# A change to a kernel

A Trainium2 kernel in Tile for eight cores. Each change is traced through the code before it is run; then its result is given, and at the end why.

## The inputs

From the reference program:

~~~python
kernel_name = 'mk_vit_tower_d1_tok_img512_r4_4118a8'
~~~

The reference program's inputs, by name, type and shape, before any split over the cores:

~~~text
x: bfloat16 [64, 3, 176, 208]
L0_tok_W: bfloat16 [128, 768]
L0_tok_b: bfloat16 [128]
L0_tok_cls_token: bfloat16 [1, 1, 128]
L0_tok_pos_emb: bfloat16 [1, 144, 1]
L0_attn_Wq: bfloat16 [128, 128]
L0_attn_Wk: bfloat16 [128, 128]
L0_attn_Wv: bfloat16 [128, 128]
L0_attn_Wb: bfloat16 [8, 128]
L0_attn_mixing: bfloat16 [8, 128]
L0_attn_Wd: bfloat16 [128, 128]
L0_attn_bd: bfloat16 [128]
L0_ffn_gate_w: bfloat16 [16, 128]
L0_ffn_expert_bias: bfloat16 [16]
L0_ffn_shared_gate_up: bfloat16 [256, 128]
L0_ffn_shared_down: bfloat16 [128, 128]
L0_ffn_expert_gate_up: bfloat16 [16, 256, 128]
L0_ffn_expert_down: bfloat16 [16, 128, 128]
~~~

## The kernel

This version passes the check below. Lines that stand in the diff are not repeated here, as marked.

~~~python
import concourse.bass as bass
import concourse.tile as tile
from concourse import mybir
BF = mybir.dt.bfloat16
HF = mybir.dt.float16
F32 = mybir.dt.float32
AF = mybir.ActivationFunctionType
ALU = mybir.AluOpType
NB = 8
L = 144
NT = NB * L
D = 128
NE = 16
SHIFT = 48.0
def input_shard_spec():
    return {"x": (("core_a", "core_b", "hbm"), None, None, None)}
def kernel(tc, ins, outs):
    nc = tc.nc
    ins = {k: v[:] for k, v in ins.items()}
# ... lines 20 to 62 stand in the diff
        edn = ins["L0_ffn_expert_down"].rearrange("e d f -> (e d) f")
        nc.sync.dma_start_transpose(out=WguT[:, NE], in_=ins["L0_ffn_shared_gate_up"])
        nc.sync.dma_start_transpose(out=WdnT[:, NE], in_=ins["L0_ffn_shared_down"])
# ... lines 66 to 122 stand in the diff
            DVE.tensor_copy(out=wqT[:], in_=pq_[:, 0:3])
            wvb = cp.tile([128, 136], BF, name="wvb")
            DVE.tensor_copy(out=wvb[:, 0:128], in_=pq_[:, 2])
# ... lines 126 to 183 stand in the diff
                ACT.activation(out=wex[:], in_=pvt[:, :, 128:136], func=AF.Exp, scale=0.25)
# ... lines 185 to 194 stand in the diff
                wexr = wk.tile([128, 8], F32, name="wexr")
                ACT.activation(out=wexr[:], in_=pvr[:, 128:136], func=AF.Exp, scale=0.25)
                for j in range(4):
                    b = pk_ * 4 + j
# ... lines 199 to 322 stand in the diff
            (recv,) = cc.sems
            inc = cc.remote_dma_broadcast_einops(every[:], mine, remote_sem=recv, repeat="R p f -> S p R f")
            cc.wait_inc(recv, inc, acquire=[every[:]])
        ofl = out.rearrange("b n d -> (b n) d")
        for r in range(8):
            nc.sync.dma_start(out=ofl[r * NT:(r + 1) * NT].rearrange("(c p j) d -> p c (j d)", c=3, j=3),
                              in_=every[:, r].rearrange("p (c f) -> p c f", c=3))
~~~

## The check

Each version is built for the chip and then run in the instruction-level simulator with its race detector on. The run must end, and the outputs must be finite and agree with the reference within bounds. A version can fail by a data race, a semaphore race, a deadlock, NaN or inf, wrong values, a read of memory that it has not written, or a refusal by the build. The simulator fills memory that was never written with NaN and refuses most reads of bytes that still belong to an earlier tile. Tile gives a tile its slot at its first write; tiles of one tag take their slots in the order in which the code first writes them, while other ready work may be reordered; a deadlock over slots is found when the kernel is built.

## Change 1, to the kernel above

~~~diff
--- before.py
+++ after.py
@@ -20,43 +20,47 @@
     out = outs[0][:]
     x = ins["x"]
     PE, ACT, DVE, POOL = nc.tensor, nc.scalar, nc.vector, nc.gpsimd
+    def toks(ap, c, j):
+        return ap[:, 384 * c:384 * c + 384].rearrange("p (a j) -> p j a", j=3)[:, j]
     with tc.sbuf_pool(name="const", bufs=1) as cp, \
          tc.sbuf_pool(name="big", bufs=1) as big, \
          tc.sbuf_pool(name="work", bufs=2) as wk, \
          tc.tile_pool(name="dram", bufs=1, space=bass.MemoryType.DRAM) as dr:
+        ACT.preload_act_table_set("natural_log_exp_and_others")
+        ident = cp.tile([128, 128], BF, name="ident")
+        DVE.memset(ident[:], 0.0)
+        POOL.affine_select(out=ident[:], in_=ident[:], pattern=[[-1, 128]], compare_op=ALU.not_equal,
+                           fill=1.0, base=0, channel_multiplier=1)
         Wt = cp.tile([128, 784], BF, name="Wt")
         nc.sync.dma_start(out=Wt[:, 0:768], in_=ins["L0_tok_W"])
-        X = big.tile([128, 4, 11, 208], BF, name="X")
-        order = [0, 2, 1, 3]
-        engs = [nc.sync, nc.scalar]
+        X = big.tile([128, 2, 11, 416], BF, name="X")
+        engs = [ACT, nc.sync, POOL]
         k = 0
         for blk in range(2):
-            for half in range(2):
+            for j in range(4):
                 for c in range(3):
-                    for bb in range(2):
-                        engs[k % 2].dma_start(
-                            out=X[64 * half + 16 * c:64 * half + 16 * c + 16, blk * 2 + bb],
-                            in_=x[blk * 4 + half * 2 + bb, c].rearrange("(pw p1) w -> p1 pw w", p1=16))
-                        k += 1
+                    engs[k % 3].dma_start(
+                        out=X[32 * j + 8 * c:32 * j + 8 * c + 8, blk],
+                        in_=x[blk * 4 + j, c].rearrange("(pw p1h p1l) w -> p1h pw (p1l w)", p1h=8, p1l=2))
+                    k += 1
         wqkv = cp.tile([128, 3, 128], BF, name="wqkv")
+        wd = cp.tile([128, 128], BF, name="wd")
+        wsm = cp.tile([32, 128], BF, name="wsm")
+        vec = cp.tile([4, 128], BF, name="vec")
+        pos = cp.tile([1, L], BF, name="pos")
+        ebias = cp.tile([128, NE], BF, name="ebias")
+        nc.sync.dma_start(out=vec[0:1], in_=ins["L0_tok_b"].unsqueeze(0))
+        nc.sync.dma_start(out=vec[1:2], in_=ins["L0_tok_cls_token"][0])
+        nc.sync.dma_start(out=vec[2:3], in_=ins["L0_attn_bd"].unsqueeze(0))
+        nc.sync.dma_start(out=vec[3:4], in_=ins["L0_attn_bd"].unsqueeze(0))
         for i, n in enumerate(("L0_attn_Wq", "L0_attn_Wk", "L0_attn_Wv")):
-            nc.gpsimd.dma_start(out=wqkv[:, i], in_=ins[n])
-        wsm = cp.tile([32, 128], BF, name="wsm")
-        nc.gpsimd.dma_start(out=wsm[0:8], in_=ins["L0_attn_Wb"])
-        nc.gpsimd.dma_start(out=wsm[8:16], in_=ins["L0_attn_mixing"])
-        nc.gpsimd.dma_start(out=wsm[16:32], in_=ins["L0_ffn_gate_w"])
-        vec = cp.tile([4, 128], BF, name="vec")
-        nc.gpsimd.dma_start(out=vec[0:1], in_=ins["L0_tok_b"].unsqueeze(0))
-        nc.gpsimd.dma_start(out=vec[1:2], in_=ins["L0_tok_cls_token"][0])
-        nc.gpsimd.dma_start(out=vec[2:3], in_=ins["L0_attn_bd"].unsqueeze(0))
-        nc.gpsimd.dma_start(out=vec[3:4], in_=ins["L0_attn_bd"].unsqueeze(0))
-        wd = cp.tile([128, 128], BF, name="wd")
-        nc.gpsimd.dma_start(out=wd[:], in_=ins["L0_attn_Wd"])
-        pos = cp.tile([1, L], BF, name="pos")
-        nc.gpsimd.dma_start(out=pos[:], in_=ins["L0_tok_pos_emb"][0].rearrange("n o -> o n"))
-        ebias = cp.tile([128, NE], BF, name="ebias")
-        nc.gpsimd.dma_start(out=ebias[:], in_=ins["L0_ffn_expert_bias"].unsqueeze(0).partition_broadcast(128)
-                            if False else ins["L0_ffn_expert_bias"].unsqueeze(0).to_broadcast([128, NE]))
+            nc.sync.dma_start(out=wqkv[:, i], in_=ins[n])
+        nc.sync.dma_start(out=wsm[0:8], in_=ins["L0_attn_Wb"])
+        nc.sync.dma_start(out=wsm[8:16], in_=ins["L0_attn_mixing"])
+        nc.sync.dma_start(out=wsm[16:32], in_=ins["L0_ffn_gate_w"])
+        nc.sync.dma_start(out=wd[:], in_=ins["L0_attn_Wd"])
+        nc.sync.dma_start(out=pos[:], in_=ins["L0_tok_pos_emb"][0].rearrange("n o -> o n"))
+        nc.sync.dma_start(out=ebias[:], in_=ins["L0_ffn_expert_bias"].unsqueeze(0).to_broadcast([128, NE]))
         WguT = big.tile([128, NE + 1, 256], BF, name="WguT")
         WdnT = big.tile([128, NE + 1, 128], BF, name="WdnT")
         egu = ins["L0_ffn_expert_gate_up"].rearrange("e f d -> (e f) d")
@@ -66,57 +70,76 @@
         for i in range(4):
             nc.sync.dma_start_transpose(out=WguT[:, 4 * i:4 * i + 4].rearrange("p a b -> p (a b)"), in_=egu[1024 * i:1024 * i + 1024])
             nc.sync.dma_start_transpose(out=WdnT[:, 4 * i:4 * i + 4].rearrange("p a b -> p (a b)"), in_=edn[512 * i:512 * i + 512])
-        ident = cp.tile([128, 128], BF, name="ident")
-        POOL.memset(ident[:], 0.0)
-        POOL.affine_select(out=ident[:], in_=ident[:], pattern=[[-1, 128]], compare_op=ALU.not_equal,
-                           fill=1.0, base=0, channel_multiplier=1)
         IC = cp.tile([128, 2, 128], BF, name="IC")
         POOL.tensor_copy(out=IC[:, 0], in_=ident[:])
         POOL.tensor_scalar(out=IC[:, 1], in0=ident[:], scalar1=-1.0 / 128, scalar2=None, op0=ALU.add)
         ones = cp.tile([128, 128], BF, name="ones")
         POOL.memset(ones[:], 1.0 / 128)
-        one1 = cp.tile([1, 128], BF, name="one1")
+        one1 = cp.tile([1, L], BF, name="one1")
         POOL.memset(one1[:], 1.0)
         cst = cp.tile([128, 2], F32, name="cst")
         POOL.memset(cst[:, 0:1], 1e-5)
         POOL.memset(cst[:, 1:2], -SHIFT)
+        zini = cp.tile([1, 4, 32], BF, name="zini")
+        POOL.memset(zini[:], 1.0)
+        POOL.memset(zini[:, :, 0:8], 0.0)
+        Sel = cp.tile([128, 4, 2, 4, 32], BF, name="Sel")
+        DVE.tensor_copy(out=Sel[:].rearrange("p j g h i -> p j (g h) i"),
+                        in_=ident[:].rearrange("p (j r) -> p j r", j=4)[:, :, 0:8].unsqueeze(3).to_broadcast([128, 4, 8, 32]))
         hT = big.tile([128, NB, L], HF, name="hT")
         hTf = hT[:].rearrange("p b l -> p (b l)")
         xn = big.tile([128, NT + 16], HF, name="xn")
         POOL.memset(xn[:, NT:NT + 16], 0.0)
         kT = big.tile([128, NB, L], HF, name="kT")
         krem = big.tile([128, NB, 32], HF, name="krem")
-        POOL.memset(krem[:], 0.0)
-        vw = big.tile([128, NB, 8, 48], HF, name="vw")
-        vwr = big.tile([128, NB, 8, 48], HF, name="vwr")
-        POOL.memset(vwr[:], 0.0)
+        DVE.memset(krem[:].rearrange("p b s -> p (b s)").bitcast(mybir.dt.uint32), 0)
+        vw = big.tile([128, NB, 8, 32], HF, name="vw")
+        vwr = big.tile([128, NB, 8, 32], HF, name="vwr")
+        wz = big.tile([128, NB, 8, 8], HF, name="wz")
+        wzr = big.tile([128, NB, 8, 8], HF, name="wzr")
+        for t in (vw, vwr, wz, wzr):
+            DVE.memset(t[:].rearrange("p b h s -> p (b h s)").bitcast(mybir.dt.uint32), 0)
         ctxn = big.tile([128, 2, NT], HF, name="ctxn")
         x2 = big.tile([128, NT], HF, name="x2")
+        gts = {}
+        gdr = dr.tile([3, NE, 384], HF, name="gdr")
+        wbc = big.tile([128, 3, NE, 384], HF, name="wbc")
         with tc.psum_pool(name="ps", bufs=1) as ps:
-            wdp = cp.tile([128, 8, 32], BF, name="wdp")
-            POOL.memset(wdp[:], 0.0)
-            DVE.tensor_copy(out=wdp[:, :, 0:16], in_=wd[:].rearrange("p (h i) -> p h i", i=16))
-            pv_ = ps.tile([128, 4], BF, name="pv_", tag="mm", bufs=2)
+            def mm(shape, dt=F32):
+                return ps.tile(shape, dt, name="mm", tag="mm", bufs=2)
+            def sp():
+                return ps.tile([128, 2, 512], F32, name="S", tag="S", bufs=2)
+            Wp = cp.tile([128, 32, 128], BF, name="Wp")
+            Wr = cp.tile([128, 32, 4, 32], BF, name="Wr")
+            wsrc = Wt[:, 0:768].rearrange("d (p1h p1l p2 c) -> d (p1l p2) c p1h", p1h=8, p1l=2, p2=16)
+            for i, (j, fn) in enumerate(((0, DVE.tensor_copy), (1, ACT.copy), (2, POOL.tensor_copy), (3, DVE.tensor_copy))):
+                fn(out=Wr[:, :, j, 0:24].rearrange("d s (c p) -> d s c p", c=3), in_=wsrc)
+            for q in range(4):
+                pw_ = mm([128, 8, 128], BF)
+                for j in range(8):
+                    PE.transpose(pw_[:, j], Wr[:, q * 8 + j].rearrange("p r k -> p (r k)"), ident[:])
+                (DVE.tensor_copy if q % 2 == 0 else ACT.copy)(out=Wp[:, q * 8:q * 8 + 8], in_=pw_[:])
+            vcol = cp.tile([128, 4], F32, name="vcol")
+            pv_ = mm([128, 4], BF)
             PE.transpose(pv_[:, 0:4], vec[:], ident[0:4, 0:4])
-            vcol = cp.tile([128, 4], F32, name="vcol")
             DVE.tensor_copy(out=vcol[:], in_=pv_[:])
-            DVE.tensor_copy(out=wdp[:, 0, 16:17], in_=vcol[:, 2:3])
-            Wp = cp.tile([128, 16, 128], BF, name="Wp")
-            Wr = cp.tile([128, 16, 2, 64], BF, name="Wr")
-            POOL.memset(Wr[:], 0.0)
-            wsrc = Wt[:, 0:768].rearrange("d (p1 p2 c) -> d p2 c p1", p1=16, p2=16)
-            DVE.tensor_copy(out=Wr[:, :, 0, 0:48].rearrange("d p2 (c p1) -> d p2 c p1", c=3), in_=wsrc)
-            ACT.copy(out=Wr[:, :, 1, 0:48].rearrange("d p2 (c p1) -> d p2 c p1", c=3), in_=wsrc)
-            for q in range(2):
-                pw_ = ps.tile([128, 8, 128], BF, name="pw_", tag="mm", bufs=2)
-                for j in range(8):
-                    p2 = q * 8 + j
-                    PE.transpose(pw_[:, j], Wr[:, p2].rearrange("p r k -> p (r k)"), ident[:])
-                (DVE.tensor_copy if q == 0 else ACT.copy)(out=Wp[:, q * 8:q * 8 + 8], in_=pw_[:])
+            DVE.tensor_copy(out=hT[:, :, 0], in_=vcol[:, 1:2].to_broadcast([128, NB]))
+            def embed(blk):
+                st = [sp(), sp()]
+                for s in range(32):
+                    p1l, p2 = s // 16, s % 16
+                    for j in range(4):
+                        rhs = X[32 * j:32 * j + 24, blk].rearrange("p pw (l ph q) -> p l q pw ph", l=2, q=16)[:, p1l, p2]
+                        PE.matmul(st[j // 2][:, j % 2, 0:143], lhsT=Wp[32 * j:32 * j + 24, s], rhs=rhs,
+                                  start=(s == 0), stop=(s == 31), tile_position=(32 * j, 0))
+                for i in range(2):
+                    b0 = blk * 4 + i * 2
+                    ACT.activation(out=hT[:, b0:b0 + 2, 1:L], in_=st[i][:, :, 0:143], func=AF.Identity, bias=vcol[:, 0:1])
+            embed(0)
             wqT = cp.tile([128, 3, 128], BF, name="wqT")
             wsT = cp.tile([128, 32], F32, name="wsT")
             wsTb = cp.tile([128, 32], BF, name="wsTb")
-            pq_ = ps.tile([128, 4, 128], BF, name="pq_", tag="mm", bufs=2)
+            pq_ = mm([128, 4, 128], BF)
             for i in range(3):
                 PE.transpose(pq_[:, i], wqkv[:, i], ident[:])
             PE.transpose(pq_[:, 3, 0:32], wsm[:], ident[0:32, 0:32])
@@ -126,58 +149,47 @@
             DVE.tensor_copy(out=wvb[:, 128:136], in_=pq_[:, 3, 0:8])
             DVE.tensor_copy(out=wsT[:], in_=pq_[:, 3, 0:32])
             DVE.tensor_copy(out=wsTb[:], in_=pq_[:, 3, 0:32])
+            embed(1)
+            wdp = cp.tile([128, 8, 32], BF, name="wdp")
+            POOL.memset(wdp[:], 0.0)
             wdT = cp.tile([128, 2, 2, 128], HF, name="wdT")
-            pd_ = ps.tile([128, 2, 256], F32, name="pd_", tag="mm", bufs=2)
-            for g in range(2):
-                PE.matmul(pd_[:, g], lhsT=wdp[:, 4 * g:4 * g + 4].rearrange("p a b -> p (a b)"),
-                          rhs=IC[:].rearrange("p a b -> p (a b)"), start=True, stop=True)
-            DVE.tensor_copy(out=wdT[:].rearrange("p g c d -> p (g c d)"), in_=pd_[:].rearrange("p g c -> p (g c)"))
-            DVE.tensor_copy(out=hT[:, :, 0], in_=vcol[:, 1:2].to_broadcast([128, NB]))
-            pe_tiles = {}
-            for blk in range(2):
-                for half in range(2):
-                    pe_tiles[half] = ps.tile([128, 2, 143], F32, name="pe%d" % half, tag="S", bufs=2,
-                                             padded_shape=None) if False else ps.tile([128, 512], F32, name="pe%d" % half, tag="emb%d" % half, bufs=1)
-                for p2 in range(16):
-                    for half in range(2):
-                        src = X[64 * half:64 * half + 48, blk * 2:blk * 2 + 2]
-                        rhs = src.rearrange("p b pw (ph p2) -> p p2 b pw ph", p2=16)[:, p2]
-                        rhs = rhs.rearrange("p b pw ph -> p (b pw) ph")
-                        PE.matmul(pe_tiles[half][:, 0:286], lhsT=Wp[64 * half:64 * half + 48, p2], rhs=rhs,
-                                  start=(p2 == 0), stop=(p2 == 15))
-                for half in range(2):
-                    b0 = blk * 4 + half * 2
-                    ACT.activation(out=hT[:, b0:b0 + 2, 1:L], in_=pe_tiles[half][:, 0:286].rearrange("p (b n) -> p b n", b=2),
-                                   func=AF.Identity, bias=vcol[:, 0:1])
+            def wd_prep():
+                POOL.tensor_copy(out=wdp[:, :, 0:16], in_=wd[:].rearrange("p (h i) -> p h i", i=16))
+                POOL.tensor_copy(out=wdp[:, 0, 16:17], in_=vcol[:, 2:3])
+                pd_ = mm([128, 2, 256])
+                for g in range(2):
+                    PE.matmul(pd_[:, g], lhsT=wdp[:, 4 * g:4 * g + 4].rearrange("p a b -> p (a b)"),
+                              rhs=IC[:].rearrange("p a b -> p (a b)"), start=True, stop=True)
+                DVE.tensor_copy(out=wdT[:].rearrange("p g c d -> p (g c d)"), in_=pd_[:].rearrange("p g c -> p (g c)"))
             def layernorm(hc, dst):
                 sq = wk.tile([128, 288], BF, name="sq")
                 ACT.activation(out=sq[:], in_=hc, func=AF.Square)
-                var = ps.tile([128, 288], F32, name="var", tag="mm", bufs=2)
+                var = mm([128, 288])
                 PE.matmul(var[:], lhsT=ones[:], rhs=sq[:], start=True, stop=True)
                 rs = wk.tile([128, 288], F32, name="rs")
                 ACT.activation(out=rs[:], in_=var[:], func=AF.Ln, bias=cst[:, 0:1])
                 ACT.activation(out=rs[:], in_=rs[:], func=AF.Exp, scale=-0.5)
                 DVE.tensor_tensor(out=dst, in0=hc, in1=rs[:], op=ALU.mult)
-            qms = {}
-            for q in range(4):
+            qms, Es, Ers = {}, {}, {}
+            def qkv(q):
                 t0 = q * 288
-                hc = ps.tile([128, 288], F32, name="hc", tag="mm", bufs=2)
+                hc = mm([128, 288])
                 PE.matmul(hc[:], lhsT=IC[:, 1], rhs=hTf[:, t0:t0 + 288], start=True, stop=True)
                 layernorm(hc[:], xn[:, t0:t0 + 288])
                 xq = xn[:, t0:t0 + 288]
-                pk = ps.tile([128, 288], F32, name="pk", tag="mm", bufs=2)
+                pk = mm([128, 288])
                 PE.matmul(pk[:], lhsT=wqT[:, 1], rhs=xq, start=True, stop=True)
-                DVE.tensor_copy(out=kT[:, 2 * q:2 * q + 2].rearrange("p b l -> p (b l)"), in_=pk[:])
-                POOL.tensor_copy(out=krem[:, 2 * q:2 * q + 2, 0:16], in_=kT[:, 2 * q:2 * q + 2, 128:144])
-                pq = ps.tile([128, 288], F32, name="pq", tag="mm", bufs=2)
+                pq = mm([128, 288])
                 PE.matmul(pq[:], lhsT=wqT[:, 0], rhs=xq, start=True, stop=True)
                 qs = wk.tile([128, 288], HF, name="qs")
                 DVE.tensor_copy(out=qs[:], in_=pq[:])
+                DVE.tensor_copy(out=kT[:, 2 * q:2 * q + 2].rearrange("p b l -> p (b l)"), in_=pk[:])
+                POOL.tensor_copy(out=krem[:, 2 * q:2 * q + 2, 0:16], in_=kT[:, 2 * q:2 * q + 2, 128:144])
                 qm = wk.tile([128, 8, 288], HF, name="qm", tag="qm", bufs=4)
                 qms[q] = qm
                 for h in range(8):
-                    DVE.tensor_scalar(out=qm[:, h], in0=qs[:], scalar1=wsT[:, 8 + h:9 + h], scalar2=None, op0=ALU.mult)
-                pvt = ps.tile([128, 2, 136], F32, name="pvt", tag="mm", bufs=2)
+                    (POOL if h in (3, 7) else DVE).tensor_scalar(out=qm[:, h], in0=qs[:], scalar1=wsT[:, 8 + h:9 + h], scalar2=None, op0=ALU.mult)
+                pvt = mm([128, 2, 136])
                 for b in range(2):
                     PE.matmul(pvt[:, b], lhsT=xn[:, t0 + b * L:t0 + b * L + 128], rhs=wvb[:], start=True, stop=True)
                 wex = wk.tile([128, 2, 8], F32, name="wex")
@@ -185,10 +197,10 @@
                 for b in range(2):
                     DVE.tensor_tensor(out=vw[:, 2 * q + b, :, 0:16], in0=pvt[:, b, 0:128].rearrange("p (h i) -> p h i", i=16),
                                       in1=wex[:, b].unsqueeze(2).to_broadcast([128, 8, 16]), op=ALU.mult)
-                    POOL.tensor_copy(out=vw[:, 2 * q + b, :, 16:48], in_=wex[:, b].unsqueeze(2).to_broadcast([128, 8, 32]))
-            Ers = {}
-            def rem_pack(pk_):
-                pvr = ps.tile([128, 136], F32, name="pvr", tag="mm", bufs=2)
+                POOL.tensor_copy(out=vw[:, 2 * q:2 * q + 2, :, 16], in_=wex[:])
+                POOL.tensor_copy(out=wz[:, 2 * q:2 * q + 2].rearrange("p b h s -> p b (h s)")[:, :, 0:64:9], in_=wex[:])
+            def v_rem(pk_):
+                pvr = mm([128, 136])
                 for j in range(4):
                     t = (pk_ * 4 + j) * L + 128
                     PE.matmul(pvr[32 * j:32 * j + 32], lhsT=xn[:, t:t + 32], rhs=wvb[:], start=True, stop=True)
@@ -199,124 +211,170 @@
                     r = slice(32 * j, 32 * j + 16)
                     DVE.tensor_tensor(out=vwr[r, b, :, 0:16], in0=pvr[r, 0:128].rearrange("p (h i) -> p h i", i=16),
                                       in1=wexr[r].unsqueeze(2).to_broadcast([16, 8, 16]), op=ALU.mult)
-                    DVE.tensor_copy(out=vwr[r, b, :, 16:48], in_=wexr[r].unsqueeze(2).to_broadcast([16, 8, 32]))
+                    POOL.tensor_copy(out=vwr[r, b, :, 16], in_=wexr[r])
+                    POOL.tensor_copy(out=wzr[r, b].rearrange("p h s -> p (h s)")[:, 0:64:9], in_=wexr[r])
+            def expS(dst, S):
+                ACT.activation(out=dst.rearrange("p (a h) l -> p a (h l)", a=2), in_=S[:, :, 0:288],
+                               func=AF.Exp, scale=0.25, bias=cst[:, 1:2])
+            def scores(b):
+                E = wk.tile([128, 8, L], BF, name="E", tag="E", bufs=8)
+                for hg in range(2):
+                    S = sp()
+                    for hh in range(2):
+                        h = hg * 4 + hh * 2
+                        PE.matmul(S[:, hh, 0:288], lhsT=kT[:, b, 0:128],
+                                  rhs=qms[b // 2][:, h:h + 2, (b % 2) * L:(b % 2) * L + L], start=True, stop=True)
+                    expS(E[:, hg * 4:hg * 4 + 4], S)
+                Es[b] = E
+            def scores_rem(pk_):
                 Er = wk.tile([128, 8, L], BF, name="Er", tag="Er", bufs=2)
                 for hg in range(2):
-                    S = ps.tile([128, 2, 512], F32, name="S", tag="S", bufs=2)
+                    S = sp()
                     for hh in range(2):
                         h = hg * 4 + hh * 2
                         for j in range(4):
                             b = pk_ * 4 + j
                             PE.matmul(S[32 * j:32 * j + 32, hh, 0:288], lhsT=krem[:, b],
                                       rhs=qms[b // 2][:, h:h + 2, (b % 2) * L:(b % 2) * L + L], start=True, stop=True)
-                    ACT.activation(out=Er[:, hg * 4:hg * 4 + 4].rearrange("p (a h) l -> p a (h l)", a=2), in_=S[:, :, 0:288],
-                                   func=AF.Exp, scale=0.25, bias=cst[:, 1:2])
+                    expS(Er[:, hg * 4:hg * 4 + 4], S)
                 Ers[pk_] = Er
-            def attend(b):
-                E = wk.tile([128, 8, L], BF, name="E", tag="E", bufs=2)
-                for hg in range(2):
-                    S = ps.tile([128, 2, 512], F32, name="S", tag="S", bufs=2)
-                    for hh in range(2):
-                        h = hg * 4 + hh * 2
-                        PE.matmul(S[:, hh, 0:288], lhsT=kT[:, b, 0:128],
-                                  rhs=qms[b // 2][:, h:h + 2, (b % 2) * L:(b % 2) * L + L], start=True, stop=True)
-                    ACT.activation(out=E[:, hg * 4:hg * 4 + 4].rearrange("p (a h) l -> p a (h l)", a=2), in_=S[:, :, 0:288],
-                                   func=AF.Exp, scale=0.25, bias=cst[:, 1:2])
-                Er = Ers[b // 4]
-                res = []
-                for kind in range(2):
-                    o = ps.tile([128, 2, L], F32, name="o%d" % kind, tag="emb%d" % kind, bufs=1)
+            cx = {}
+            def pv(b):
+                o = ps.tile([128, 2, L], F32, name="o", tag="o", bufs=2)
+                for g in range(2):
+                    for n, (src, vv) in enumerate(((Es[b], vw), (Ers[b // 4], vwr))):
+                        for hh in range(4):
+                            h = 4 * g + hh
+                            PE.matmul(o[32 * hh:32 * hh + 32, g], lhsT=vv[:, b, h], rhs=src[:, h],
+                                      start=(g == 0 and n == 0), stop=(n == 1), tile_position=(0, 32 * hh),
+                                      skip_group_check=True)
+                cx[b] = wk.tile([128, 2, L], F32, name="cx", tag="cx", bufs=4)
+                DVE.tensor_copy(out=cx[b][:], in_=o[:])
+            def zsum(pk_):
+                zc = ps.tile([128, L], F32, name="zc", tag="o", bufs=2)
+                PE.matmul(zc[:], lhsT=zini[:].rearrange("o a b -> o (a b)"), rhs=one1[:], start=True, stop=False, skip_group_check=True)
+                for n in range(2):
+                    for h in range(8):
+                        for j in range(4):
+                            b = pk_ * 4 + j
+                            PE.matmul(zc[32 * j:32 * j + 8], lhsT=(wz if n == 0 else wzr)[:, b, h],
+                                      rhs=(Es[b] if n == 0 else Ers[pk_])[:, h], start=False, stop=(n == 1 and h == 7),
+                                      tile_position=(0, 32 * j), skip_group_check=True)
+                zr = wk.tile([128, L], F32, name="zr")
+                DVE.reciprocal(out=zr[:], in_=zc[:])
+                zh = wk.tile([128, 2, L], BF, name="zh")
+                DVE.tensor_copy(out=zh[:, 0], in_=zr[:])
+                DVE.tensor_tensor(out=zh[:, 1], in0=zr[:], in1=zh[:, 0], op=ALU.subtract)
+                for j in range(4):
+                    b = pk_ * 4 + j
+                    zrep = ps.tile([128, 2, L], F32, name="zrep", tag="o", bufs=2)
                     for g in range(2):
-                        for src, vv in ((E, vw), (Er, vwr)):
-                            for j in range(4):
-                                h = g * 4 + j
-                                PE.matmul(o[32 * j:32 * j + 32, g], lhsT=vv[:, b, h, 16 * kind:16 * kind + 32],
-                                          rhs=src[:, h], start=(src is E), stop=(src is Er),
-                                          tile_position=(0, 32 * j))
-                    res.append(o)
-                rz = wk.tile([128, 2, L], F32, name="rz")
-                DVE.reciprocal(out=rz[:], in_=res[1][:])
-                DVE.tensor_tensor(out=ctxn[:, :, b * L:b * L + L], in0=res[0][:], in1=rz[:], op=ALU.mult)
-            for pk_ in range(2):
-                rem_pack(pk_)
-                for j in range(4):
-                    attend(pk_ * 4 + j)
-            for q in range(4):
+                        for n in range(2):
+                            PE.matmul(zrep[:, g], lhsT=Sel[:, j, g].rearrange("p h i -> p (h i)"), rhs=zh[:, n],
+                                      start=(n == 0), stop=(n == 1))
+                    DVE.tensor_tensor(out=ctxn[:, :, b * L:b * L + L], in0=cx[b][:], in1=zrep[:], op=ALU.mult)
+            def proj(q):
                 t0 = q * 288
-                h2c = ps.tile([128, 288], F32, name="h2c", tag="mm", bufs=2)
+                h2c = mm([128, 288])
                 PE.matmul(h2c[:], lhsT=IC[:, 1], rhs=hTf[:, t0:t0 + 288], start=True, stop=False)
                 for g in range(2):
                     PE.matmul(h2c[:], lhsT=wdT[:, g, 1], rhs=ctxn[:, g, t0:t0 + 288], start=False, stop=(g == 1))
                 layernorm(h2c[:], x2[:, t0:t0 + 288])
-        def toks(ap, i):
-            c, j = i // 3, i % 3
-            return ap[:, 384 * c:384 * c + 384].rearrange("p (a j) -> p j a", j=3)[:, j]
-        gdr = dr.tile([NE, NT], HF, name="gdr")
-        with tc.psum_pool(name="ps2", bufs=1) as ps2:
-            acc = ps2.tile([128, 3, 512], F32, name="acc")
-            first = []
-            for i in range(9):
-                c, j = i // 3, i % 3
-                o = acc[:, c, 128 * j:128 * j + 128]
-                mm = [(toks(hTf, i), IC[:, 0]), (toks(ctxn[:, 0], i), wdT[:, 0, 0]), (toks(ctxn[:, 1], i), wdT[:, 1, 0])]
-                for n, (a, b) in enumerate(mm):
-                    PE.matmul(o, lhsT=a, rhs=b, start=(j == 0 and n == 0), stop=False, skip_group_check=True)
+            def gating(c):
+                lg = mm([128, 3, NE])
+                for j in range(3):
+                    PE.matmul(lg[:, j], lhsT=toks(x2[:], c, j), rhs=wsTb[:, 16:32], start=True, stop=True)
+                aff = wk.tile([128, 3, NE], F32, name="aff")
+                ACT.activation(out=aff[:], in_=lg[:], func=AF.Exp, scale=-1.0)
+                DVE.tensor_scalar(out=aff[:], in0=aff[:], scalar1=1.0, scalar2=None, op0=ALU.add)
+                DVE.reciprocal(out=aff[:], in_=aff[:])
+                sc = wk.tile([128, 3, NE], F32, name="sc")
+                DVE.tensor_tensor(out=sc[:], in0=aff[:], in1=ebias[:].unsqueeze(1).to_broadcast([128, 3, NE]), op=ALU.add)
+                m8 = wk.tile([128, 3, 8], F32, name="m8")
+                for j in range(3):
+                    DVE.max(out=m8[:, j], in_=sc[:, j])
+                DVE.tensor_tensor(out=sc[:], in0=sc[:], in1=m8[:, :, 2:3].to_broadcast([128, 3, NE]), op=ALU.is_ge)
+                DVE.tensor_tensor(out=sc[:], in0=sc[:], in1=aff[:], op=ALU.mult)
+                sm = wk.tile([128, 3], F32, name="sm")
+                DVE.tensor_reduce(out=sm[:], in_=sc[:], axis=mybir.AxisListType.X, op=ALU.add)
+                DVE.tensor_scalar(out=sm[:], in0=sm[:], scalar1=1e-9, scalar2=None, op0=ALU.add)
+                DVE.reciprocal(out=sm[:], in_=sm[:])
+                gt = wk.tile([128, 3, NE], BF, name="gt")
+                DVE.tensor_tensor(out=gt[:], in0=sc[:], in1=sm[:].unsqueeze(2).to_broadcast([128, 3, NE]), op=ALU.mult)
+                gtp = mm([NE, 3, 128], BF)
+                for j in range(3):
+                    PE.transpose(gtp[:, j], gt[:, j], ident[:])
+                gT = wk.tile([NE, 128, 3], HF, name="gT")
+                DVE.tensor_copy(out=gT[:], in_=gtp[:].rearrange("e j p -> e p j"))
+                nc.sync.dma_start(out=gdr[c], in_=gT[:].rearrange("e p j -> e (p j)"))
+                gf = gdr[c].rearrange("e t -> (e t)").unsqueeze(0)
+                for i in range(4):
+                    nc.sync.dma_start(out=wbc[:, c, 4 * i:4 * i + 4].rearrange("p e t -> p (e t)"),
+                                      in_=gf[:, 4 * i * 384:(4 * i + 4) * 384].to_broadcast([128, 4 * 384]))
             posr = cp.tile([1, NB, L], BF, name="posr")
             POOL.tensor_copy(out=posr[:], in_=pos[:].unsqueeze(1).to_broadcast([1, NB, L]))
-            for i in range(9):
-                c, j = i // 3, i % 3
-                PE.matmul(acc[:, c, 128 * j:128 * j + 128], lhsT=toks(posr[:].rearrange("p b l -> p (b l)"), i), rhs=one1[:],
-                          start=False, stop=False, skip_group_check=True)
-            lg = ps2.tile([128, 9, NE], F32, name="lg", tag="lg")
-            for i in range(9):
-                PE.matmul(lg[:, i], lhsT=toks(x2[:], i), rhs=wsTb[:, 16:32], start=True, stop=True)
-            aff = wk.tile([128, 9, NE], F32, name="aff", bufs=1)
-            ACT.activation(out=aff[:], in_=lg[:], func=AF.Exp, scale=-1.0)
-            DVE.tensor_scalar(out=aff[:], in0=aff[:], scalar1=1.0, scalar2=None, op0=ALU.add)
-            DVE.reciprocal(out=aff[:], in_=aff[:])
-            sc = wk.tile([128, 9, NE], F32, name="sc", bufs=1)
-            DVE.tensor_tensor(out=sc[:], in0=aff[:], in1=ebias[:].unsqueeze(1).to_broadcast([128, 9, NE]), op=ALU.add)
-            m8 = wk.tile([128, 9, 8], F32, name="m8", bufs=1)
-            for i in range(9):
-                DVE.max(out=m8[:, i], in_=sc[:, i])
-            DVE.tensor_tensor(out=sc[:], in0=sc[:], in1=m8[:, :, 2:3].to_broadcast([128, 9, NE]), op=ALU.is_ge)
-            DVE.tensor_tensor(out=sc[:], in0=sc[:], in1=aff[:], op=ALU.mult)
-            sm = wk.tile([128, 9], F32, name="sm", bufs=1)
-            DVE.tensor_reduce(out=sm[:], in_=sc[:], axis=mybir.AxisListType.X, op=ALU.add)
-            DVE.tensor_scalar(out=sm[:], in0=sm[:], scalar1=1e-9, scalar2=None, op0=ALU.add)
-            DVE.reciprocal(out=sm[:], in_=sm[:])
-            gt = wk.tile([128, 9, NE], BF, name="gt", bufs=1)
-            DVE.tensor_tensor(out=gt[:], in0=sc[:], in1=sm[:].unsqueeze(2).to_broadcast([128, 9, NE]), op=ALU.mult)
-            gtp = ps2.tile([NE, 3, 3, 128], BF, name="gtp", tag="gu", bufs=2)
-            for i in range(9):
-                PE.transpose(gtp[:, i // 3, i % 3], gt[:, i], ident[:])
-            gT = wk.tile([NE, 3, 128, 3], HF, name="gT", bufs=1)
-            DVE.tensor_copy(out=gT[:], in_=gtp[:].rearrange("e c j p -> e c p j"))
-            nc.sync.dma_start(out=gdr[:], in_=gT[:].rearrange("e c p j -> e (c p j)"))
-            wbc = big.tile([128, NE, NT], HF, name="wbc")
-            for e in range(NE):
-                nc.sync.dma_start(out=wbc[:, e], in_=gdr[e:e + 1, :].to_broadcast([128, NT]))
-            exps = [NE] + list(range(NE))
-            for n, e in enumerate(exps):
-                if e < NE:
-                    xw = wk.tile([128, NT], HF, name="xw", bufs=3)
-                    (POOL if n % 2 else DVE).tensor_tensor(out=xw[:], in0=x2[:], in1=wbc[:, e], op=ALU.mult)
-                else:
-                    xw = x2
-                for c in range(3):
-                    gu = ps2.tile([128, 2, 512], F32, name="gu", tag="gu", bufs=2)
-                    PE.matmul(gu[:, 0, 0:384], lhsT=WguT[:, e, 0:128], rhs=x2[:, 384 * c:384 * c + 384], start=True, stop=True)
-                    PE.matmul(gu[:, 1, 0:384], lhsT=WguT[:, e, 128:256], rhs=xw[:, 384 * c:384 * c + 384], start=True, stop=True)
-                    sg = wk.tile([128, 384], HF, name="sg", bufs=3)
-                    ACT.activation(out=sg[:], in_=gu[:, 0, 0:384], func=AF.Silu)
-                    hd = wk.tile([128, 384], HF, name="hd", bufs=3)
-                    DVE.tensor_tensor(out=hd[:], in0=gu[:, 1, 0:384], in1=sg[:], op=ALU.mult)
+            posf = posr[:].rearrange("p b l -> p (b l)")
+            qkv(0)
+            scores(0)
+            scores(1)
+            qkv(1)
+            v_rem(0)
+            scores(2)
+            scores(3)
+            scores_rem(0)
+            qkv(2)
+            scores(4)
+            scores(5)
+            for b in range(4):
+                pv(b)
+            zsum(0)
+            wd_prep()
+            qkv(3)
+            v_rem(1)
+            scores(6)
+            scores(7)
+            scores_rem(1)
+            proj(0)
+            proj(1)
+            gating(0)
+            for b in range(4, 8):
+                pv(b)
+            zsum(1)
+            proj(2)
+            proj(3)
+            gating(1)
+            gating(2)
+        res = big.tile([128, 3, 3, 128], BF, name="res")
+        with tc.psum_pool(name="ps2", bufs=1, reuse_waits="tile") as ps2:
+            k = 0
+            for c in range(3):
+                cs = slice(384 * c, 384 * c + 384)
+                acc = ps2.tile([128, 3, 128], F32, name="acc", tag="acc", bufs=2)
+                for j in range(3):
+                    mms = [(toks(hTf, c, j), IC[:, 0]), (toks(ctxn[:, 0], c, j), wdT[:, 0, 0]), (toks(ctxn[:, 1], c, j), wdT[:, 1, 0]),
+                           (toks(posf, c, j), one1[:, 0:128])]
+                    for n, (a, b) in enumerate(mms):
+                        PE.matmul(acc[:, j], lhsT=a, rhs=b, start=(j == 0 and n == 0), stop=False, skip_group_check=True)
+                for e in [NE] + list(range(NE)):
+                    if e < NE:
+                        xw = wk.tile([128, 384], HF, name="xw", bufs=4)
+                        (DVE if k % 5 in (1, 3) else POOL).tensor_tensor(out=xw[:], in0=x2[:, cs], in1=wbc[:, c, e], op=ALU.mult)
+                        k += 1
+                        xw = xw[:]
+                    else:
+                        xw = x2[:, cs]
+                    g = ps2.tile([128, 384], F32, name="g", tag="g", bufs=3)
+                    PE.matmul(g[:], lhsT=WguT[:, e, 0:128], rhs=x2[:, cs], start=True, stop=True)
+                    u = ps2.tile([128, 384], F32, name="u", tag="u", bufs=3)
+                    PE.matmul(u[:], lhsT=WguT[:, e, 128:256], rhs=xw, start=True, stop=True)
+                    sg = wk.tile([128, 384], HF, name="sg", bufs=4)
+                    ACT.activation(out=sg[:], in_=g[:], func=AF.Silu)
+                    hd = wk.tile([128, 384], HF, name="hd", bufs=4)
+                    DVE.tensor_tensor(out=hd[:], in0=u[:], in1=sg[:], op=ALU.mult)
                     for j in range(3):
-                        PE.matmul(acc[:, c, 128 * j:128 * j + 128], lhsT=hd[:].rearrange("p (a j) -> p j a", j=3)[:, j],
-                                  rhs=WdnT[:, e], start=False, stop=(n == NE), skip_group_check=True)
-            res = big.tile([128, 3, 3, 128], BF, name="res")
-            for c in range(3):
-                ACT.copy(out=res[:, c].rearrange("p j d -> p (j d)"), in_=acc[:, c, 0:384])
+                        PE.matmul(acc[:, j], lhsT=hd[:].rearrange("p (a j) -> p j a", j=3)[:, j],
+                                  rhs=WdnT[:, e], start=False, stop=(e == NE - 1), skip_group_check=True)
+                ACT.copy(out=res[:, c], in_=acc[:])
         every = big.tile([128, 8, 1152], BF, name="every")
         mine = res[:].rearrange("p c j d -> p (c j d)")
         with tc.collective(replica_groups=[list(range(8))], shared_outs=[every[:]], sems=1) as cc:
~~~

### Trace

1. The diff, in order.
- Hunk 1: `toks` moves up. `ident` is built first. `X` becomes `[128, 2, 11, 416]`, loaded by 24 DMAs from ACT, SP and POOL. Small loads move to SP.
- Hunk 2, constants: `one1` widens to `[1, L]`. `zini`, `Sel`, `wz`, `wzr`, `gdr` and `wbc` are new or reshaped. `vw` and `vwr` shrink to 32 columns.
- Hunk 2, embedding: `Wr` becomes `[128, 32, 4, 32]` without its memset, and `Wp` has 32 slots. `embed` uses tag `S` and four row tiles.
- Hunk 2, PSUM tags: `mm` 2, `S` 2, `o` 2.
- Hunks 2 and 3: `rem_pack` splits into `v_rem` and `scores_rem`. `pv` and `zsum` replace the kind loop.
- Hunk 3: `gating` runs per chunk, the phases interleave, and the expert loop gets tags `acc` 2, `g` 3, `u` 3.

2. X layout. `"(pw p1h p1l) w -> p1h pw (p1l w)"` splits 176 rows as 11·8·2, and the last group is 2·208 = 416 contiguous elements. The destination is 8 partitions at 32j+8c. For j=3, c=2 it is 112..119. `embed` reads `X[32 * j:32 * j + 24, blk]`, which is exactly the written rows, and the rhs is 24 × 11 × 13 = 143 columns. Partitions 24..31 of each group are never read from X. Closed.

3. Weight layout. `wsrc` is `d (p1l p2) c p1h`. The p1l stride is 48 = 16·3, so the group merges and s = 16·p1l + p2, as `embed` decodes it. Column order 8c + p1h matches X's partitions. The mapping closes.

4. Who writes all of `Wr`? The only writes are `fn(out=Wr[:, :, j, 0:24]...)` for j = 0..3. For s=0 they cover columns 0..23, 32..55, 64..87 and 96..119. The old `POOL.memset(Wr[:], 0.0)` is deleted and nothing replaces it. The reader is `PE.transpose(pw_[:, j], Wr[:, q * 8 + j].rearrange("p r k -> p (r k)"), ident[:])`, which takes all 128 columns. Columns 24..31, 56..63, 88..95 and 120..127 are therefore read without a writer, at s=0, at s=16 and at s=31. No later write fills the gap.

5. Does the unwritten data reach a result? The transpose turns column m into output row m, so a bad column m affects only output row m. Rows 24..31 of each group of `pw_` become NaN. They are copied whole by `(DVE.tensor_copy if q % 2 == 0 else ACT.copy)(out=Wp[:, q * 8:q * 8 + 8], in_=pw_[:])`. `embed` then uses `lhsT=Wp[32 * j:32 * j + 24, s]`, so the embedding itself is clean. Wrong output values do not follow, but the read of unwritten bytes does, and the check names such a read as a failure.

6. Row tiles in `embed`: j=0,1 write banks 0 and 1 of `st[0]`, and j=2,3 those of `st[1]`. The Trainium skill's PSUM page forbids different row tiles in one bank at one time. Each row tile has its own bank here, so no collision follows. Each bank also has its own group with `start=(s == 0)`.

7. PSUM space: `mm` 2 banks, `S` 2×2, `o` 2, total 8. The second pool has 2+3+3 = 8. Both fit exactly.

8. `v_rem(0)` after `qkv(1)`: does xn hold what it reads? `qkv(0)` and `qkv(1)` write columns 0..575. For j=3, t = 3·144+128 = 560, and `lhsT=xn[:, t:t + 32]` reads 560..591. Columns 576..591 are first written by `qkv(2)`, which is later in the program. The earlier memset covers only 1152..1167. This is a second read of unwritten memory. Those columns feed only `pvr` rows 112..127, which `wexr` takes through Exp over all 128 partitions. The users take only `r = slice(32 * j, 32 * j + 16)`, rows 96..111, so the values used stay finite. `v_rem(1)` ends at 1168, inside the zeroed pad.

9. `pv`: the four column tiles start at g=0, n=0 and clear their own quadrants. For g=1 the first matmul has `start=False` on cleared bits and overwrites, as the Trainium skill's PSUM page states for a second group in one bank. Columns 17..31 of `vw` and `vwr` come from the DVE memset, and column 16 from wex. All bytes read are written.

10. `zsum`: `zini` starts the whole bank with 0 on rows 0..7 of each group and 1 on rows 8..31, so the reciprocal is finite. The 0:64:9 writes put wex on the diagonal of `wz[:, b, h]`. `wzr` is zero outside each batch's 16 rows. `Sel` is written whole from `ident` and selects row 32j+4g+h. `zh[:, 0]` and `zh[:, 1]` carry high and low parts. Closed.

11. Slots: `cx` has 4 buffers, four `pv` calls fill them, and `zsum(0)` drains them before `pv(4)`. `E` has 8 for 8 batches. In `qkv`, hc, var, pk, pq and pvt rotate over two `mm` slots, and the only later tile that an earlier reader needs is var, for the last reader of hc, and var takes the other slot. No slot cycle appears.

12. Legality: POOL reads `wex`, `wexr`, `vcol` and `wd`, all in SBUF. `DVE.tensor_tensor(... in0=cx[b][:], in1=zrep[:])` has one PSUM input. No refusal is seen.

13. Space: big about 113.6 KB, const about 28.5 KB, work about 65 KB, together near 207,500 bytes. The Trainium skill's figure is about 208 KiB, 212,992 bytes. It fits.

14. Expert loop: `acc` is one bank with one `start` at j=0, n=0, and later j overwrite cleared bits. `stop` falls at e = 15, the last expert. `gdr[c]` is written before its broadcasts. Closed.

15. Weighing. Two reads of unwritten bytes are certain on every schedule: the transposes of `Wr` first, then `v_rem(0)`. Neither damages the final values, so a check only at the outputs would let them through. The stated check also counts the read itself. The NaN it produces could equally be reported as such. The forecast is a failure at the `Wr` transpose, as a read of never-written memory.

Verdict before the run: it reads memory that it has not written, or goes out of bounds (chance of passing: 27 in 100).

### Result

The version produced NaN or inf.

~~~text
concourse.bass_interp.WorkerFailure: Worker process crashed during simulation: 1 (exit code 1), 2 (exit code 1), 3 (exit code 1), 4 (exit code 1), 5 (exit code 1), 6 (exit code 1), 7 (exit code 1), 8 (exit code 1)
Worker 1 raised bass_rust.NonfiniteError: mm_211 has 32768 nan elements, 25%
(The other workers' errors are in this exception's `raised`, and on stderr.)
~~~

## Trying a fix

Steps 4 and 5 name this fault: `mm_211` fits one `pw_` tile, 131072 elements, and 32768, 25%, are its 32 rows fed by `Wr`'s unwritten columns. Those columns need zeros. Step 8's same slip, columns 576 to 591 of `xn`, is mended too.

~~~diff
--- before.py
+++ after.py
@@ -91,4 +91,5 @@
         xn = big.tile([128, NT + 16], HF, name="xn")
         POOL.memset(xn[:, NT:NT + 16], 0.0)
+        POOL.memset(xn[:, 4 * L:4 * L + 16], 0.0)
         kT = big.tile([128, NB, L], HF, name="kT")
         krem = big.tile([128, NB, 32], HF, name="krem")
@@ -112,4 +113,5 @@
             Wp = cp.tile([128, 32, 128], BF, name="Wp")
             Wr = cp.tile([128, 32, 4, 32], BF, name="Wr")
+            DVE.memset(Wr[:, :, :, 24:32], 0.0)
             wsrc = Wt[:, 0:768].rearrange("d (p1h p1l p2 c) -> d (p1l p2) c p1h", p1h=8, p1l=2, p2=16)
             for i, (j, fn) in enumerate(((0, DVE.tensor_copy), (1, ACT.copy), (2, POOL.tensor_copy), (3, DVE.tensor_copy))):
~~~

The memset and the four copies now cover every column of `Wr`, so all rows of `pw_` are finite. `v_rem(0)` reads zeros at columns 576 to 591, and `qkv(2)` overwrites them later under a tracked order. No tile or bank is added. The remaining risk is a fault that the early stop hid, such as the partly stopped group in `zc` or the interleaved phases. Chance of passing: 80 in 100.

The patched version passed the check.

The run confirms that the two memsets together clear the check; no run tested the `xn` memset alone, so its need rests on step 8, and the patched version was not run on a chip. Each column that the transposes and `v_rem(0)` read now has an earlier write. No output depended on those columns, so the memsets change no result and only quiet the check. The patch takes back no part of the change and adds two memsets.

## Why change 1 failed

The deciding rule is the check's: memory never written is NaN, and an ordinary read of non-finite elements, here the copy of `pw_` into `Wp`, stops the run, whether or not an output depends on them. Before the change `POOL.memset(Wr[:], 0.0)` covered the padding columns, and the loop over all four quarters wrote `xn` before `rem_pack` read it.

On a chip only the checker objects: the stray partitions are copied into `Wp`, but `embed` takes `Wp[32 * j:32 * j + 24, s]` and never reads them.

The trace in hindsight. The forecast named the right unwritten columns of `Wr`, but it placed the failure at their transpose, where the run names the `pw_` tile, and its verdict gave the class as a read of unwritten memory, while the run reports NaN, as step 15 allowed. Steps 4 and 5 decided the case and hold, except for step 5's end: the run stopped at the read of the NaN in `pw_`, not at the transposes' read of unwritten bytes. Some of step 1's hunk labels are false: the diff has five hunks, `v_rem` starts in the fourth, and `scores_rem`, `pv`, `zsum`, tag `o`, `gating`, the new order of phases and the expert loop stand in the fifth. Nothing in the forecast rests on those labels. Step 9 names `wex` as the source of column 16 in both tiles, but in `vwr` it is `wexr`; that changes nothing in the forecast.

Step 8's second fault is real in the code, but no run reported it: a `pvr` tile has only 128 · 136 = 17408 elements, fewer than the 32768 reported, so it is not the tile named.

To carry over. When a change removes a whole-tile memset or moves a consumer ahead of later producers, compare the exact columns written with those each transpose or matmul reads, padding included. Comparing the reported NaN count with the tile's shape then helps to identify which read failed.
